# A change to a kernel

A Trainium2 kernel in Tile for eight cores. Each change is traced through the code before it is run; then its result is given, and at the end why.

## The inputs

From the reference program:

~~~python
kernel_name = 'mk_cond_resid_d2_seqx_r2_08221c'
~~~

The reference program's inputs, by name, type and shape, before any split over the cores:

~~~text
x: bfloat16 [4, 1024, 1024]
cond_2048: bfloat16 [4, 1024]
L0_cond_W_emb: bfloat16 [1024, 2048]
L0_cond_b_emb: bfloat16 [2048]
L0_cond_g_norm: bfloat16 [1024]
L0_cond_W_qkv: bfloat16 [1024, 3072]
L0_cond_g_q: bfloat16 [64]
L0_cond_g_k: bfloat16 [64]
L0_cond_W_out: bfloat16 [1024, 1024]
L1_cond_b: bfloat16 [1024]
~~~

## The kernel

This version passes the check below.

~~~python
import concourse.bass as bass
import concourse.tile as tile
from concourse import mybir
from concourse.libnrt import PhysicalAddress, get_dma_mask_from_physical, logical_to_physical_core_id
from concourse.masks import make_identity
BF = mybir.dt.bfloat16
F32 = mybir.dt.float32
A = mybir.AluOpType
AF = mybir.ActivationFunctionType
POOL = mybir.EngineType.Pool
SP = mybir.EngineType.SP
ALL = ("core_a", "core_b", "hbm")
PAIR = ("core_a", "core_b")
def input_shard_spec():
    return {
        "x": (PAIR, None, None),
        "L0_cond_W_emb": (None, ALL),
        "L0_cond_W_out": (None, "hbm"),
        "L1_cond_b": ("hbm",),
    }
def _target(arm, r):
    base = arm.logical - arm.logical % 8
    phys = logical_to_physical_core_id(base + r, arm.node_id_4)
    pa = PhysicalAddress.from_phys(phys, node_id=arm.node_id_4)
    return pa, get_dma_mask_from_physical(arm.pa.phys, phys)
def kernel(tc, ins, outs):
    nc = tc.nc
    x, cond = ins["x"], ins["cond_2048"]
    We, be = ins["L0_cond_W_emb"], ins["L0_cond_b_emb"]
    gn, Wqkv = ins["L0_cond_g_norm"], ins["L0_cond_W_qkv"]
    gq, gk = ins["L0_cond_g_q"], ins["L0_cond_g_k"]
    Wo, b1 = ins["L0_cond_W_out"], ins["L1_cond_b"]
    out = outs[0]
    pieces = [(0, 2), (256, 2), (512, 2), (768, 1), (896, 1)]
    gath = [nc.dram_tensor(f"gath{i}", [8, 128, n, 512], BF, kind="Internal") for i, (_, n) in enumerate(pieces)]
    qb = [(0, 256), (256, 256), (512, 256), (768, 128), (896, 128)]
    sq_blk = [(0, 512), (512, 256), (768, 128), (896, 128)]
    trips = [(0, 0, 4), (1, 0, 4), (2, 0, 4), (3, 0, 4), (4, 0, 3), (4, 3, 4)]
    pid = nc.partition_id()
    half = pid & 1
    ENG = mybir.EngineType
    with (
        tc.sbuf_pool(name="sb", bufs=1) as sb,
        tc.sbuf_pool(name="wk", bufs=2) as wk,
        tc.sbuf_pool(name="pt", bufs=3) as pt,
        tc.psum_pool(name="psS", bufs=2) as psS,
        tc.psum_pool(name="psA", bufs=4) as psA,
        tc.manual_schedule(engines={ENG.PE, ENG.Activation, ENG.DVE, ENG.Pool, ENG.SP}),
    ):
        ident = sb.tile([128, 128], BF, name="ident")
        rows = [sb.tile([128, 128], BF, name=f"rows{i}") for i in range(2)]
        We_s = sb.tile([128, 8, 256], BF, name="We_s")
        xt = [sb.tile([128, 1024], BF, name=f"xt{i}") for i in range(8)]
        W_s = [[sb.tile([128, 8, 256], BF, name=f"W{i}{j}") for j in range(2)] for i in range(2)]
        Wv = sb.tile([128, 8, 512], BF, name="Wv")
        Wo_s = [sb.tile([128, 4, 512], BF, name=f"Wo{i}") for i in range(2)]
        b1_s = sb.tile([128, 512], BF, name="b1_s")
        oT = [sb.tile([128, 4, n], BF, name=f"oT{i}") for i, (_, n) in enumerate(qb)]
        peer = [sb.tile([128, p1 - p0, qb[b][1]], BF, name=f"peer{i}") for i, (b, p0, p1) in enumerate(trips)]
        ssr = sb.tile([128, 8, 2], F32, name="ssr")
        ost = [sb.tile([128, n, 512], BF, name=f"ost{i}") for i, (_, n) in enumerate(pieces)]
        for t in rows:
            nc.vector.memset(t[:], 0.0)
        nc.scalar.dma_start(out=rows[0][0:32, :], in_=cond[:, :].rearrange("b (k c) -> (b k) c", c=128))
        nc.scalar.preload_act_table_set("natural_log_exp_and_others")
        nc.sync.dma_start(out=We_s[:], in_=We[:, :].rearrange("(k p) c -> p k c", p=128))
        nc.scalar.dma_start(out=rows[1][0:16, :], in_=be[:].rearrange("(r c) -> r c", c=128))
        nc.scalar.dma_start(out=rows[1][16:24, :], in_=gn[:].rearrange("(r c) -> r c", c=128))
        for w, g in enumerate((gq, gk)):
            nc.scalar.dma_start(
                out=rows[1][24 + w : 25 + w, :].rearrange("a (d c) -> a d c", d=2),
                in_=g[:].rearrange("(a d c) -> a d c", a=1, d=1).broadcast_to([1, 2, 64]),
            )
        xr = x[0, :, :].rearrange("(n p) d -> p n d", p=128)
        Wr = Wqkv[:, :].rearrange("(k p) c -> p k c", p=128)
        for i in range(4):
            nc.sync.dma_start(out=xt[i][:], in_=xr[:, i, :])
        for w in (1, 0):
            nc.sync.dma_start(out=W_s[w][0][:], in_=Wr[:, :, bass.ds(half * 512 + 1024 * w, 256)])
        for i in range(4, 8):
            nc.sync.dma_start(out=xt[i][:], in_=xr[:, i, :])
        nc.sync.dma_start(out=Wv[:], in_=Wr[:, :, bass.ds(half * 512 + 2048, 512)])
        for w in range(2):
            nc.sync.dma_start(out=W_s[w][1][:], in_=Wr[:, :, bass.ds(half * 512 + 1024 * w + 256, 256)])
        nc.sync.dma_start(
            out=Wo_s[0][:], in_=Wo[bass.ds(half * 512, 512), :].rearrange("(k p) c -> p k c", p=128)
        )
        nc.sync.dma_start(
            out=Wo_s[1][:], in_=Wo[bass.ds(512 - half * 512, 512), :].rearrange("(k p) c -> p k c", p=128)
        )
        nc.sync.dma_start(out=b1_s[:], in_=b1[:].rearrange("(a c) -> a c", a=1).broadcast_to([128, 512]))
        make_identity(nc, ident[:])
        e6 = sb.tile([128, 1], F32, name="e6")
        nc.vector.memset(e6[:], 1e-6)
        with tc.collective(
            replica_groups=[list(range(8))],
            shared_outs=[ssr[:], *[t[:] for t in peer], *[t[:, :, :, :] for t in gath]],
            sems=12,
        ) as cc:
            cps = psA.tile([128, 128], BF, name="cps", tag="acc")
            nc.tensor.transpose(cps[:], rows[0][:], ident[:])
            condT = sb.tile([128, 8, 4], BF, name="condT")
            nc.vector.tensor_copy(condT[:], cps[:, 0:32].rearrange("p (b k) -> p k b", b=4))
            eps = psA.tile([128, 2, 4], F32, name="eps", tag="acc")
            for c in range(2):
                for k in range(8):
                    nc.tensor.matmul(
                        eps[:, c, :],
                        We_s[:, k, 128 * c : 128 * c + 128],
                        condT[:, k, :],
                        start=(k == 0),
                        stop=(k == 7),
                    )
            ssm = sb.tile([128, 2, 4, 2], F32, name="ssm")
            nc.vector.tensor_copy(ssm[:], eps[:].unsqueeze(3).broadcast_to([128, 2, 4, 2]))
            inc = cc.remote_dma_broadcast_einops(
                ssr[:],
                ssm[:].rearrange("p c b d -> p c (b d)"),
                remote_sem=cc.sems[0],
                rearrange="R p c S -> S p R c",
            )
            cc.wait_inc(cc.sems[0], inc, acquire=[ssr[:]])
            vps = psA.tile([128, 128], BF, name="vps", tag="acc")
            nc.tensor.transpose(vps[:], rows[1][:], ident[:])
            vec = sb.tile([128, 26], F32, name="vec")
            ssx = sb.tile([128, 8], F32, name="ssx")
            rx = sb.tile([128, 8], F32, name="rx")
            xnT = sb.tile([128, 8, 1024], BF, name="xnT")
            dg = {}
            KO = (4, 5, 6, 7, 0, 1, 2, 3)
            def x_stats(i):
                scr = wk.tile([128, 1024], BF, name="scr", tag=f"scr{i % 2}", bufs=1)
                if i % 2 == 0:
                    nc.scalar.activation(scr[:], xt[i][:], AF.Square, accum_out=ssx[:, i : i + 1])
                else:
                    nc.vector.scalar_tensor_tensor(
                        scr[:], xt[i][:], 1.0, xt[i][:], A.mult, A.mult, accum_out=ssx[:, i : i + 1]
                    )
            def x_rms(i):
                sl = slice(i, i + 1)
                nc.scalar.activation(rx[:, sl], ssx[:, sl], AF.Ln, scale=1.0 / 1024, bias=e6[:])
                nc.scalar.activation(rx[:, sl], rx[:, sl], AF.Exp, scale=-0.5)
                dg[i] = wk.tile([128, 128], BF, name=f"dg{i}", tag="dg", bufs=8)
                if i % 4 in (1, 2):
                    nc.scalar.activation(dg[i][:], ident[:], AF.Identity, scale=rx[:, sl])
                else:
                    nc.vector.tensor_scalar(dg[i][:], ident[:], rx[:, sl], None, A.mult)
            def x_tr(ps, i, db):
                c = 128 * (i % 4)
                nc.tensor.matmul(
                    ps[:, c : c + 128], xt[i][:, 128 * db : 128 * db + 128], dg[i][:], start=True, stop=True
                )
            def x_mod(ps, th, db):
                dst = xnT[:, db, 512 * th : 512 * th + 512]
                if db % 2 == 0:
                    nc.vector.tensor_scalar(
                        dst, ps, s1[:, db : db + 1], ssb[:, 8 + db : 9 + db], A.mult, A.add
                    )
                else:
                    nc.scalar.activation(
                        dst, ps, AF.Identity, scale=s1[:, db : db + 1], bias=ssb[:, 8 + db : 9 + db]
                    )
            def x_banks(n):
                big = [psS.tile([128, 2, 512], F32, name="psxx", tag="S") for _ in range(2)]
                return [big[i // 2][:, i % 2, :] for i in range(4)] + [
                    psA.tile([128, 512], F32, name="psx", tag="acc")[:] for _ in range(n)
                ]
            x_stats(0)
            x_stats(1)
            nc.vector.tensor_copy(vec[:], vps[:, 0:26])
            x_rms(0)
            x_stats(2)
            x_stats(3)
            for i in range(1, 4):
                x_rms(i)
            ssb = sb.tile([128, 16], F32, name="ssb")
            nc.vector.tensor_tensor(ssb[:], ssr[:].rearrange("p r c -> p (r c)"), vec[:, 0:16], A.add)
            s1 = sb.tile([128, 8], F32, name="s1")
            nc.vector.scalar_tensor_tensor(s1[:], ssb[:, 0:8], 1.0, vec[:, 16:24], A.add, A.mult)
            psx = x_banks(4)
            for i in range(4):
                for db in KO:
                    x_tr(psx[db], i, db)
            for db in KO:
                x_mod(psx[db], 0, db)
            msk = sb.tile([128, 4], BF, name="msk")
            gg = sb.tile([128, 1], F32, name="gg")
            g8 = sb.tile([128, 1], F32, name="g8")
            nc.gpsimd.tensor_tensor(gg[:], vec[:, 24:25], vec[:, 25:26], A.mult)
            nc.gpsimd.tensor_scalar(g8[:], gg[:], 0.125, None, A.mult)
            nc.gpsimd.tensor_tensor(gg[:], gg[:], gg[:], A.mult)
            nc.gpsimd.memset(msk[:], 0.0)
            for hh in range(2):
                sl = slice(64 * hh, 64 * hh + 64)
                nc.gpsimd.memset(msk[sl, hh : hh + 1], 1.0)
                nc.gpsimd.tensor_copy(msk[sl, 2 + hh : 3 + hh], gg[sl, :])
            V = sb.tile([128, 8, 8, 65], BF, name="V")
            nc.gpsimd.memset(V[:, :, :, 64:65], 1.0)
            xpT = sb.tile([128, 4, 1027], BF, name="xpT")
            nc.gpsimd.memset(xpT[:, :, 0:3], 0.0)
            dgc = sb.tile([128, 4, 4, 128], BF, name="dgc")
            wc = sb.tile([128, 4, 4], F32, name="wc")
            def late_consts(m):
                if m == 0:
                    nc.gpsimd.tensor_copy(wc[:], condT[:, bass.ds((nc.gpsimd.partition_id() & 1) * 4, 4), :])
                    nc.gpsimd.tensor_scalar(wc[:, :, 3:4], wc[:, :, 3:4], 1.0, None, A.add)
                for j in range(4):
                    nc.gpsimd.tensor_scalar(dgc[:, m, j, :], ident[:], wc[:, m, j : j + 1], None, A.mult)
                blk = Wo_s[0][:, m, 128 * m : 128 * m + 128]
                nc.gpsimd.tensor_tensor(blk, blk, ident[:], A.add)
            qT = [sb.tile([128, 1024], BF, name=f"qT{p}") for p in range(4)]
            kT = [sb.tile([128, 1024], BF, name=f"kT{p}") for p in range(4)]
            rq = sb.tile([128, 2, 4, 4, 2], BF, name="rq")
            G = sb.tile([128, 2, 4, 4, 2], F32, name="G")
            raw, sq, rb = {}, {}, {}
            def U(p, w, th, late=False):
                ps = psA.tile([128, 512], F32, name="psq", tag="acc")
                for i, k in enumerate(KO):
                    nc.tensor.matmul(
                        ps[:],
                        W_s[w][p // 2][:, k, 128 * (p % 2) : 128 * (p % 2) + 128],
                        xnT[:, k, 512 * th : 512 * th + 512],
                        start=(i == 0),
                        stop=(i == 7),
                    )
                def evac():
                    sq[p, w, th] = wk.tile([128, 512], BF, name="sq", tag="sq", bufs=5)
                    raw[p, w, th] = wk.tile([128, 512], BF, name="raw", tag="raw", bufs=6)
                    nc.scalar.activation(sq[p, w, th][:], ps[:], AF.Square)
                    nc.vector.tensor_copy(raw[p, w, th][:], ps[:])
                if late:
                    return evac
                evac()
            def N1(p, w, th):
                n = 2 if w else 4
                ssq = psA.tile([128, 4, n], F32, name="ssq", tag="acc")
                for i in range(4):
                    nc.tensor.matmul(
                        ssq[:, i, :], sq[p, w, th][:, 128 * i : 128 * i + 128], msk[:, 0:n], start=True, stop=True
                    )
                ln = wk.tile([128, 4, 2], F32, name="ln", tag="ln")
                nc.scalar.activation(ln[:], ssq[:, :, 0:2], AF.Ln, scale=1.0 / 64, bias=e6[:])
                if w:
                    r = wk.tile([128, 4, 2], BF, name="r", tag="r")[:]
                else:
                    r = rq[:, th, p, :, :]
                nc.scalar.activation(r, ln[:], AF.Exp, scale=-0.5)
                if not w:
                    nc.vector.tensor_copy(G[:, th, p, :, :], ssq[:, :, 2:4])
                rb[p, w, th] = wk.tile([128, 4, 2, 64], BF, name="rb", tag="rb", bufs=4)
                nc.gpsimd.tensor_copy(rb[p, w, th][:], r.unsqueeze(3).broadcast_to([128, 4, 2, 64]))
            def N2(p, w, th):
                R = psA.tile([128, 512], F32, name="R", tag="acc")
                for i in range(4):
                    nc.tensor.matmul(
                        R[:, 128 * i : 128 * i + 128], rb[p, w, th][:, i, :, :], ident[:], start=True, stop=True
                    )
                sl = slice(512 * th, 512 * th + 512)
                if w:
                    nc.vector.tensor_tensor(kT[p][:, sl], raw[p, w, th][:], R[:], A.mult)
                else:
                    nc.vector.scalar_tensor_tensor(qT[p][:, sl], raw[p, w, th][:], g8[:], R[:], A.mult, A.mult)
            def VU(t):
                ps = psA.tile([128, 512], F32, name="psv", tag="acc")
                for k in range(8):
                    nc.tensor.matmul(
                        ps[:],
                        xnT[:, k, 128 * t : 128 * t + 128],
                        Wv[:, k, :],
                        start=(k == 0),
                        stop=(k == 7),
                    )
                nc.vector.tensor_copy(V[:, t, :, 0:64], ps[:].rearrange("p (h d) -> p h d", h=8))
            PT = {}
            def S(p, s, kts):
                q0, n = sq_blk[s]
                if (p, s) not in PT:
                    g = {512: 1, 256: 2, 128: 4}[n]
                    t = pt.tile([128, g, 8, 2, n], BF, name="PT", tag="PT")
                    for a in range(g):
                        PT[p + a, s] = t[:, a]
                g = 512 // n
                for k0 in kts[::g]:
                    ps = psS.tile([128, 2, g, n], F32, name="S", tag="S")
                    for j in range(g):
                        for hh in range(2):
                            sl = slice(64 * hh, 64 * hh + 64)
                            nc.tensor.matmul(
                                ps[:, hh, j, :],
                                kT[p][sl, 128 * (k0 + j) : 128 * (k0 + j) + 128],
                                qT[p][sl, q0 : q0 + n],
                                start=True,
                                stop=True,
                            )
                    nc.scalar.activation(
                        PT[p, s][:, k0 : k0 + g, :, :].rearrange("p j h q -> p h j q"), ps[:], AF.Exp
                    )
            def SH(p, b):
                S(p, 0, (2 * b, 2 * b + 1))
            def SQ(p, s, b):
                S(p, s, tuple(range(4 * b, 4 * b + 4)))
            o_t = {}
            def PV(p, b):
                q0, n = qb[b]
                s = max(i for i, (r, _) in enumerate(sq_blk) if r <= q0)
                c0, n = q0 - sq_blk[s][0], n // 128
                o = o_t[p, b] = wk.tile([128, 2, 128], BF, name="o", tag="o", bufs=4)
                for hh in range(2):
                    ps = psA.tile([128, 2, 65], F32, name="pso", tag="acc")
                    for a in range(n):
                        for kt in range(8):
                            nc.tensor.matmul(
                                ps[:, a, :],
                                PT[p, s][:, kt, hh, c0 + 128 * a : c0 + 128 * a + 128],
                                V[:, kt, 2 * p + hh, :],
                                start=(kt == 0),
                                stop=(kt == 7),
                            )
                    rc = wk.tile([128, 2, 1], F32, name="rc", tag="rc")
                    nc.vector.reciprocal(rc[:, 0:n, :], ps[:, 0:n, 64:65])
                    nc.vector.tensor_tensor(
                        o[:, 0:n, 64 * hh : 64 * hh + 64],
                        ps[:, 0:n, 0:64],
                        rc[:, 0:n, :].broadcast_to([128, n, 64]),
                        A.mult,
                    )
            def OT(p, b):
                n = qb[b][1]
                tp = psA.tile([128, 256], BF, name="tp", tag="acc")
                for a in range(n // 128):
                    nc.tensor.transpose(tp[:, 128 * a : 128 * a + 128], o_t[p, b][:, a, :], ident[:])
                nc.vector.tensor_copy(oT[b][:, p, :], tp[:, 0:n])
            def send_o(i):
                b, p0, p1 = trips[i]
                for arm in tc.SwitchCoreId([POOL], n=128):
                    pa, mask = _target(arm, (arm.logical % 8) ^ 1)
                    cc.remote_dma(
                        peer[i][:],
                        oT[b][:, p0:p1, :],
                        remote_sem=cc.sems[1 + i],
                        pid=pa.pnc,
                        routing_id=pa.rid,
                        dma_engine_mask=mask,
                    )
                    cc.wait_inc(cc.sems[1 + i], bin(mask).count("1"), acquire=[peer[i][:]])
            ops = {}
            pe_half = nc.tensor.partition_id() & 1
            def OPa(b, m, np=4):
                t0, n = qb[b]
                ps = ops[b, m] = psA.tile([128, 512], F32, name="psu", tag="acc")
                ms = slice(128 * m, 128 * m + 128)
                for p in range(np):
                    nc.tensor.matmul(ps[:, 0:n], Wo_s[0][:, p, ms], oT[b][:, p, :], start=(p == 0), stop=False)
                for i in range(n // 128):
                    nc.tensor.matmul(
                        ps[:, 128 * i : 128 * i + 128],
                        xt[t0 // 128 + i][:, bass.ds(pe_half * 512 + 128 * m, 128)],
                        ident[:],
                        start=False,
                        stop=False,
                    )
            def OPb(i, m):
                b, p0, p1 = trips[i]
                t0, n = qb[b]
                ps = ops[b, m]
                ms = slice(128 * m, 128 * m + 128)
                for p in range(p0, p1):
                    nc.tensor.matmul(ps[:, 0:n], Wo_s[1][:, p, ms], peer[i][:, p - p0, :], start=False, stop=(p == 3))
                if p1 == 4:
                    nc.vector.tensor_copy(xpT[:, m, 3 + t0 : 3 + t0 + n], ps[:, 0:n])
            def OPc(b, m):
                n = qb[b][1]
                nc.tensor.matmul(
                    ops[b, m][:, 0:n], Wo_s[0][:, 3, 128 * m : 128 * m + 128], oT[b][:, 3, :], start=False, stop=False
                )
            def OP(b, m):
                OPa(b, m)
                OPb(b, m)
            def CV(t):
                for pc, (r0, n) in enumerate(pieces):
                    if r0 <= 128 * t < r0 + 128 * n:
                        break
                i = t - r0 // 128
                ps = psA.tile([128, 512], F32, name="psc", tag="acc")
                t0 = 128 * t
                for m in range(4):
                    for j in range(4):
                        nc.tensor.matmul(
                            ps[:, 128 * m : 128 * m + 128],
                            xpT[:, m, t0 + j : t0 + j + 128],
                            dgc[:, m, j, :],
                            start=(j == 0),
                            stop=(j == 3),
                        )
                nc.vector.tensor_tensor(ost[pc][:, i, :], ps[:], b1_s[:], A.add)
            cva = {}
            def CVV(pc):
                t0 = pieces[pc][0]
                y = cva[pc] = wk.tile([128, 4, 256], BF, name="cvy", tag="cvy", bufs=1)
                acc = wk.tile([128, 2, 256], F32, name="cvacc", tag="cvacc", bufs=1)
                for m in range(4):
                    tap = lambda j: xpT[:, m, t0 + j : t0 + j + 256]
                    a0 = acc[:, m % 2, :]
                    nc.vector.tensor_scalar(a0, tap(0), wc[:, m, 0:1], None, A.mult)
                    for j in range(1, 4):
                        nc.vector.scalar_tensor_tensor(
                            y[:, m, :] if j == 3 else a0, tap(j), wc[:, m, j : j + 1], a0, A.mult, A.add
                        )
            def CVT(pc):
                for i in range(2):
                    ps = psA.tile([128, 512], BF, name="psc", tag="acc")
                    for m in range(4):
                        nc.tensor.transpose(
                            ps[:, 128 * m : 128 * m + 128], cva[pc][:, m, 128 * i : 128 * i + 128], ident[:]
                        )
                    nc.vector.tensor_tensor(ost[pc][:, i, :], ps[:], b1_s[:], A.add)
            def send_out(pc):
                r0, n = pieces[pc]
                orows = out[:, r0 : r0 + 128 * n, :].rearrange("b (i p) (h c) -> b h p i c", p=128, h=2)
                sem = cc.sems[7 + pc]
                for arm in tc.SwitchCoreId([POOL, SP], n=128):
                    r = arm.logical % 8
                    if r:
                        pa, mask = _target(arm, 0)
                        cc.remote_dma(
                            gath[pc][r, :, :, :],
                            ost[pc][:],
                            remote_sem=sem,
                            pid=pa.pnc,
                            routing_id=pa.rid,
                            dma_engine_mask=mask,
                        )
                    else:
                        tot = sum(
                            bin(get_dma_mask_from_physical(_target(arm, k)[0].phys, arm.pa.phys)).count("1")
                            for k in range(1, 8)
                        )
                        nc.sync.dma_start(out=orows[0, 0], in_=ost[pc][:])
                        cc.wait_inc(sem, tot, acquire=[gath[pc][:, :, :, :]])
                        nc.sync.dma_start(out=orows[0, 1], in_=gath[pc][1, :, :, :])
                        for bb in range(1, 4):
                            if n == 1:
                                nc.sync.dma_start(
                                    out=out[bb, r0 : r0 + 128, :].rearrange("p (h c) -> p h c", h=2),
                                    in_=gath[pc][2 * bb : 2 * bb + 2, :, 0, :].rearrange("h p c -> p h c"),
                                )
                            else:
                                for h in range(2):
                                    nc.sync.dma_start(out=orows[bb, h], in_=gath[pc][2 * bb + h, :, :, :])
            e1 = U(0, 1, 0, True)
            e2 = U(0, 0, 0, True)
            e3 = U(1, 1, 0, True)
            for i in range(4, 8):
                x_stats(i)
            x_rms(4)
            x_rms(5)
            x_rms(6)
            x_rms(7)
            e1()
            psx = x_banks(0)
            for db in range(4):
                for i in range(4, 8):
                    x_tr(psx[db], i, db)
            e2()
            e3()
            N1(0, 1, 0)
            N1(0, 0, 0)
            for db in range(4):
                x_mod(psx[db], 1, db)
            def x_late(db):
                ps = psA.tile([128, 512], F32, name="psx", tag="acc")
                for i in range(4, 8):
                    x_tr(ps, i, db)
                x_mod(ps[:], 1, db)
            U(1, 0, 0)
            x_late(4); x_late(5)
            N2(0, 1, 0)
            VU(0)
            N2(0, 0, 0)
            x_late(6); x_late(7)
            VU(1)
            SH(0, 0); U(0, 1, 1); N1(1, 1, 0); N1(1, 0, 0)
            SH(0, 1); U(1, 1, 1); N1(0, 1, 1); N2(1, 1, 0)
            VU(2); N2(0, 1, 1); N2(1, 0, 0)
            SH(0, 2); VU(3); N1(1, 1, 1)
            SH(0, 3); VU(4); U(2, 1, 0); N2(1, 1, 1)
            SH(1, 0); VU(5); N1(2, 1, 0)
            SH(1, 1); U(2, 0, 0); VU(6); N2(2, 1, 0)
            SH(1, 2); U(2, 1, 1); VU(7); N1(2, 0, 0)
            SH(1, 3); N1(2, 1, 1); PV(0, 0); N2(2, 0, 0)
            late_consts(0)
            SH(2, 0); PV(0, 1); U(3, 1, 0); N2(2, 1, 1)
            SH(2, 1); U(3, 0, 0); N1(3, 1, 0); OT(0, 0)
            SH(2, 2); U(3, 1, 1); N1(3, 0, 0); N2(3, 1, 0); OT(0, 1)
            late_consts(1)
            SH(2, 3); PV(1, 0); N1(3, 1, 1); N2(3, 0, 0)
            SH(3, 0); PV(1, 1); N2(3, 1, 1); OT(1, 0)
            late_consts(2)
            SH(3, 1); U(0, 0, 1); OT(1, 1)
            SH(3, 2); U(1, 0, 1); N1(0, 0, 1)
            late_consts(3)
            SH(3, 3); PV(2, 0); U(2, 0, 1); N1(1, 0, 1); N2(0, 0, 1)
            SQ(0, 1, 0); U(3, 0, 1); N1(2, 0, 1); OT(2, 0); N2(1, 0, 1)
            SQ(0, 1, 1); PV(2, 1); PV(3, 0); N1(3, 0, 1); N2(2, 0, 1); OT(2, 1); OT(3, 0)
            send_o(0)
            SQ(1, 1, 0); PV(3, 1); N2(3, 0, 1)
            SQ(1, 1, 1); OP(0, 0); OT(3, 1)
            send_o(1)
            SQ(2, 1, 0); OP(0, 1); PV(0, 2)
            SQ(2, 1, 1); OP(0, 2); OP(0, 3)
            CVV(0)
            SQ(3, 1, 0); OP(1, 0); OT(0, 2); PV(1, 2); OP(1, 1)
            SQ(3, 1, 1); OP(1, 2); OT(1, 2); OP(1, 3)
            CVT(0)
            send_out(0)
            CVV(1)
            SQ(0, 2, 0); PV(2, 2)
            SQ(0, 2, 1)
            SQ(1, 2, 0); OT(2, 2); PV(3, 2)
            SQ(1, 2, 1); CVT(1); OT(3, 2)
            send_o(2)
            send_out(1)
            SQ(2, 2, 0); PV(0, 3)
            SQ(2, 2, 1); OP(2, 0)
            SQ(3, 2, 0); PV(1, 3); OP(2, 1)
            SQ(3, 2, 1); OT(0, 3); OP(2, 2)
            SQ(0, 3, 0); PV(2, 3); OP(2, 3); OT(1, 3)
            CVV(2)
            SQ(0, 3, 1); PV(3, 3); OT(2, 3)
            SQ(1, 3, 0); OT(3, 3)
            send_o(3)
            SQ(1, 3, 1); PV(0, 4)
            SQ(2, 3, 0); CVT(2)
            send_out(2)
            SQ(2, 3, 1); PV(1, 4); OT(0, 4)
            SQ(3, 3, 0); OP(3, 0); OP(3, 1); OT(1, 4)
            SQ(3, 3, 1); PV(2, 4); OP(3, 2); OP(3, 3); OT(2, 4)
            send_o(4)
            OPa(4, 0, 3)
            PV(3, 4)
            CV(6)
            OT(3, 4)
            send_o(5)
            send_out(3)
            for m in range(1, 4):
                OPa(4, m, 3)
            for m in range(4):
                OPc(4, m)
                OPb(4, m)
            for m in range(4):
                OPb(5, m)
            CV(7)
            send_out(4)
~~~

## The check

Each version is built for the chip and then run in the instruction-level simulator with its race detector on. The run must end, and the outputs must be finite and agree with the reference within bounds. A version can fail by a data race, a semaphore race, a deadlock, NaN or inf, wrong values, a read of memory that it has not written, or a refusal by the build. The simulator fills memory that was never written with NaN and refuses most reads of bytes that still belong to an earlier tile. Tile gives a tile its slot at its first write; tiles of one tag take their slots in the order in which the code first writes them, while other ready work may be reordered; a deadlock over slots is found when the kernel is built.

## Change 1, to the kernel above

~~~diff
--- before.py
+++ after.py
@@ -394,18 +394,18 @@
                         )
                 nc.vector.tensor_tensor(ost[pc][:, i, :], ps[:], b1_s[:], A.add)
             cva = {}
-            def CVV(pc):
+            def CVV(pc, m):
                 t0 = pieces[pc][0]
-                y = cva[pc] = wk.tile([128, 4, 256], BF, name="cvy", tag="cvy", bufs=1)
-                acc = wk.tile([128, 2, 256], F32, name="cvacc", tag="cvacc", bufs=1)
-                for m in range(4):
-                    tap = lambda j: xpT[:, m, t0 + j : t0 + j + 256]
-                    a0 = acc[:, m % 2, :]
-                    nc.vector.tensor_scalar(a0, tap(0), wc[:, m, 0:1], None, A.mult)
-                    for j in range(1, 4):
-                        nc.vector.scalar_tensor_tensor(
-                            y[:, m, :] if j == 3 else a0, tap(j), wc[:, m, j : j + 1], a0, A.mult, A.add
-                        )
+                if m == 0:
+                    cva[pc] = wk.tile([128, 4, 256], BF, name="cvy", tag="cvy", bufs=1)
+                acc = wk.tile([128, 256], F32, name="cvacc", tag="cvacc", bufs=2)
+                for j in range(4):
+                    src = xpT[:, m, t0 + j : t0 + j + 256]
+                    if j == 0:
+                        nc.vector.tensor_scalar(acc[:], src, wc[:, m, 0:1], None, A.mult)
+                    else:
+                        dst = cva[pc][:, m, :] if j == 3 else acc[:]
+                        nc.vector.scalar_tensor_tensor(dst, src, wc[:, m, j : j + 1], acc[:], A.mult, A.add)
             def CVT(pc):
                 for i in range(2):
                     ps = psA.tile([128, 512], BF, name="psc", tag="acc")
@@ -414,6 +414,9 @@
                             ps[:, 128 * m : 128 * m + 128], cva[pc][:, m, 128 * i : 128 * i + 128], ident[:]
                         )
                     nc.vector.tensor_tensor(ost[pc][:, i, :], ps[:], b1_s[:], A.add)
+            def OV(b, m):
+                OP(b, m)
+                CVV(b, m)
             def send_out(pc):
                 r0, n = pieces[pc]
                 orows = out[:, r0 : r0 + 128 * n, :].rearrange("b (i p) (h c) -> b h p i c", p=128, h=2)
@@ -501,48 +504,45 @@
             late_consts(3)
             SH(3, 3); PV(2, 0); U(2, 0, 1); N1(1, 0, 1); N2(0, 0, 1)
             SQ(0, 1, 0); U(3, 0, 1); N1(2, 0, 1); OT(2, 0); N2(1, 0, 1)
-            SQ(0, 1, 1); PV(2, 1); PV(3, 0); N1(3, 0, 1); N2(2, 0, 1); OT(2, 1); OT(3, 0)
+            SQ(0, 1, 1); PV(3, 0); PV(2, 1); N1(3, 0, 1); N2(2, 0, 1); OT(3, 0)
             send_o(0)
-            SQ(1, 1, 0); PV(3, 1); N2(3, 0, 1)
-            SQ(1, 1, 1); OP(0, 0); OT(3, 1)
+            SQ(1, 1, 0); OT(2, 1); PV(3, 1); N2(3, 0, 1)
+            SQ(1, 1, 1); OV(0, 0); OT(3, 1)
             send_o(1)
-            SQ(2, 1, 0); OP(0, 1); PV(0, 2)
-            SQ(2, 1, 1); OP(0, 2); OP(0, 3)
-            CVV(0)
-            SQ(3, 1, 0); OP(1, 0); OT(0, 2); PV(1, 2); OP(1, 1)
-            SQ(3, 1, 1); OP(1, 2); OT(1, 2); OP(1, 3)
-            CVT(0)
+            PV(0, 2)
+            SQ(2, 1, 0); OV(0, 1); OT(0, 2)
+            SQ(2, 1, 1); OV(0, 2); PV(1, 2)
+            SQ(3, 1, 0); OV(0, 3); OT(1, 2)
+            SQ(3, 1, 1); OV(1, 0); PV(2, 2)
+            SQ(0, 2, 0); OT(2, 2); CVT(0)
             send_out(0)
-            CVV(1)
-            SQ(0, 2, 0); PV(2, 2)
-            SQ(0, 2, 1)
-            SQ(1, 2, 0); OT(2, 2); PV(3, 2)
-            SQ(1, 2, 1); CVT(1); OT(3, 2)
+            SQ(0, 2, 1); OV(1, 1)
+            SQ(1, 2, 0); PV(3, 2)
+            SQ(1, 2, 1); OV(1, 2); OT(3, 2)
             send_o(2)
+            SQ(2, 2, 0); PV(0, 3)
+            SQ(2, 2, 1); OV(1, 3); OT(0, 3)
+            SQ(3, 2, 0); PV(1, 3)
+            SQ(3, 2, 1); CVT(1); OT(1, 3)
             send_out(1)
-            SQ(2, 2, 0); PV(0, 3)
-            SQ(2, 2, 1); OP(2, 0)
-            SQ(3, 2, 0); PV(1, 3); OP(2, 1)
-            SQ(3, 2, 1); OT(0, 3); OP(2, 2)
-            SQ(0, 3, 0); PV(2, 3); OP(2, 3); OT(1, 3)
-            CVV(2)
-            SQ(0, 3, 1); PV(3, 3); OT(2, 3)
-            SQ(1, 3, 0); OT(3, 3)
+            SQ(0, 3, 0); PV(2, 3); OV(2, 0)
+            SQ(0, 3, 1); PV(3, 3); OT(2, 3); OT(3, 3)
             send_o(3)
-            SQ(1, 3, 1); PV(0, 4)
-            SQ(2, 3, 0); CVT(2)
+            SQ(1, 3, 0); OV(2, 1); PV(0, 4)
+            SQ(1, 3, 1); OV(2, 2)
+            SQ(2, 3, 0); OT(0, 4); OV(2, 3)
+            SQ(2, 3, 1); PV(1, 4)
+            SQ(3, 3, 0); OP(3, 0); OT(1, 4); CVT(2)
             send_out(2)
-            SQ(2, 3, 1); PV(1, 4); OT(0, 4)
-            SQ(3, 3, 0); OP(3, 0); OP(3, 1); OT(1, 4)
-            SQ(3, 3, 1); PV(2, 4); OP(3, 2); OP(3, 3); OT(2, 4)
+            SQ(3, 3, 1); PV(2, 4); OP(3, 1); OT(2, 4)
             send_o(4)
-            OPa(4, 0, 3)
+            OP(3, 2); OP(3, 3)
             PV(3, 4)
             CV(6)
             OT(3, 4)
             send_o(5)
             send_out(3)
-            for m in range(1, 4):
+            for m in range(4):
                 OPa(4, m, 3)
             for m in range(4):
                 OPc(4, m)
~~~

### Trace

1. The diff, hunk by hunk.
 - `CVV(pc, m)`: one column block m per call. `cva[pc]` is made only at m == 0 (tag `cvy`, bufs=1). `acc` becomes [128, 256] F32, tag `cvacc`, bufs=2.
 - `OV(b, m)`: new name. It runs `OP(b, m)` and then `CVV(b, m)`.
 - Schedule: PV/OT/SQ/OP calls are rearranged from `SQ(0, 1, 1)` on, and the CVV work is spread through OV. CVT(0), CVT(1), CVT(2) and the sends move. Tags touched: `acc` (4 banks), `S`, `PT` (3), `o` (4), `rc` (2), `cvy` (1), `cvacc` (2).
 - Tail: `OPa(4, 0, 3)` moves behind CV(6)/OT(3, 4), into `for m in range(4)`.

2. Space and operands. `cvacc` was one slot of 2 × 256 × 4 = 2048 bytes and is now two slots of 1024 bytes. `cvy` is unchanged at 2048 bytes. The DVE operands are the same forms as before: an SBUF BF tap, a [128, 1] F32 scalar from `wc`, and an F32 accumulator. No legality question arises.

3. Are the taps written before they are read? CVV(0, m) reads xpT[:, m, j : j+256] for j = 0..3, columns 0..258. Columns 0..2 come from `nc.gpsimd.memset(xpT[:, :, 0:3], 0.0)`. Columns 3..258 come from OPb(0, m), which OV calls just before. CVV(1, m) reads columns 256..514: 256..258 are from block 0 and 259..514 from OPb(1, m). All four OV(0, m) precede OV(1, 0). CVV(2, m) reads 512..770 in the same way. CV(6) reads 768..898, written by OP(2, m) and OP(3, m), all earlier in the text. The coverage is complete.

4. Are the o and oT operands ready? send_o(0) needs oT[0] for p = 0..3; OT(3, 0) stands on the line before it. send_o(1) needs OT(2, 1) and OT(3, 1), both before it. send_o(2) follows OT(0, 2), OT(1, 2), OT(2, 2), OT(3, 2). send_o(3) follows OT(2, 3) and OT(3, 3), with OT(0, 3) and OT(1, 3) earlier. send_o(4) carries p 0..2 and follows OT(2, 4). Each OP(b, ·) stands after its send_o(b). At most a few `o` tiles are open, within 4.

5. Does `PT` (3 slots) fill up? Tiles in first-write order: (0,0), (1,0), (2,0), (3,0), (p01, s1), (p23, s1), (all, s2), (all, s3). At SQ(2, 1, 0) the sixth is needed; (2,0) and (3,0) were finished by PV(2, 1) and PV(3, 1). At SQ(0, 2, 0) the seventh is needed; PV(3, 1) and PV(1, 2) stand before it. At SQ(0, 3, 0) the eighth is needed; PV(3, 2) stands before it. The textual order always frees a slot first. Each PV also follows its SQ calls: PV(0, 2) comes after SQ(0, 1, 1), and PV(2, 4) after SQ(2, 3, 1).

6. Now `cvy`, with one slot. Where is cva[0] last read, and where is cva[1] first written? The schedule reads:
 `SQ(3, 1, 0); OV(0, 3); OT(1, 2)`
 `SQ(3, 1, 1); OV(1, 0); PV(2, 2)`
 `SQ(0, 2, 0); OT(2, 2); CVT(0)`
 cva[0] is read by the transposes of CVT(0), eight of them, on TensorE. cva[1] is first written inside OV(1, 0), at j == 3, by `dst = cva[pc][:, m, :] if j == 3 else acc[:]`. A slot is taken at first write, so the instructions j = 0..2 can run. The j = 3 write needs the slot of cva[0], which is freed only after CVT(0)'s last transpose. That transpose stands later in the text. In the earlier version CVV(1) stood after CVT(0), so the slot was released first.

7. Can CVT(0) reach its transposes while that write waits? VectorE order as written: evacuation of OP(1, 0), CVV(1, 0) j = 0, 1, 2, 3, then PV(2, 2)'s `nc.vector.reciprocal` and `tensor_tensor` into `o_t[2, 2]`, then OT(2, 2)'s copy, then CVT(0)'s adds. TensorE order: OP(1, 0), PV(2, 2) matmuls, the SQ(0, 2, 0) matmuls, OT(2, 2) transposes, CVT(0) transposes.
 OT(2, 2) does `nc.tensor.transpose(tp[...], o_t[p, b][:, a, :], ident[:])`, and o_t[2, 2] is produced by the DVE instructions behind the waiting j = 3 write. The Trainium skill's PSUM page gives VectorE a strict FIFO queue, and its TensorE page keeps MATMULs in program order, a transpose being one. The circle is: DVE j = 3 write → CVT(0) transposes (PE) → OT(2, 2) transposes (PE, earlier) → o_t[2, 2] (DVE, behind the j = 3 write).

8. Could reordering break the circle? PV(2, 2)'s DVE work does not depend on CVV(1, 0). A scheduler free to hoist it would let OT(2, 2) and CVT(0) go first, and the slot would free. The kernel, however, opens `tc.manual_schedule(engines={ENG.PE, ENG.Activation, ENG.DVE, ENG.Pool, ENG.SP})`, which names both engines of the circle, and the hand interleaving below it makes sense only if written order is kept on them. The body of manual_schedule is not printed; its name and engine set are the evidence. Under kept order no instruction of the circle can move.

9. Is the same pattern repeated for piece 2? CVT(1) is in `SQ(3, 2, 1); CVT(1); OT(1, 3)`, and OV(2, 0) stands on the `SQ(0, 3, 0)` line after it. cva[1] is released before cva[2]'s first write. Only the step from piece 0 to piece 1 is inverted.

10. `cvacc` with bufs=2: each tile is written and read wholly on VectorE within one call, so tile n+2 follows the last read of tile n in that queue. This adds no circle.

11. `acc` at the tail: four OPa(4, m) tiles hold all 4 slots until `OPb(5, m)` evacuates them. Their last earlier neighbours are CV(6) and OT(3, 4), evacuated by DVE without needing the new tiles. OPc needs OT(3, 4), already before. CV(7) comes after the evacuations. Four of four fit.

12. Remote order. On Pool the sequence is send_o(0), send_o(1), send_out(0), send_o(2), send_out(1), send_o(3), send_out(2), send_o(4), send_o(5), send_out(3), send_out(4), as before. Semaphores `cc.sems[1 + i]` and `cc.sems[7 + pc]` keep their indices, and their increments are unchanged.

13. Weighing. Data coverage, PSUM slots, PT slots and semaphores close. The one fault is the single `cvy` slot asked for by CVV(1, 0) before CVT(0) has read its previous tenant, with PE's path to CVT(0) passing through DVE work queued behind that write. With written order kept it is certain on every run and does not depend on timing. The expected form is a slot deadlock found when the kernel is built. The residual doubt is whether the scheduler may lift PV(2, 2)'s VectorE work over the blocked write.

Verdict before the run: it deadlocks (chance of passing: 14 in 100).

### Result

The version deadlocked.

~~~text
concourse.bass_interp.DeadlockException: Deadlock detected!
Tile cvy_2253 (needed by I-2258, InstTensorScalarPtr from kernel.py::408) is waiting for a slot of tag 'cvy' (without tag= or offset=, a tile's tag is its name) of pool 'wk' (bufs=1); all of that tag's slots are held by cvy_1784.
If the tiles on a line above must be live at the same time, raise bufs= for their tag or give some of them another tag.
Core 0, ins I-2278, InstReciprocal from kernel.py::320 deadlocked waiting for instruction I-2258, InstTensorScalarPtr from kernel.py::408 to start in instruction I-2278
Core 0, ins I-2279, InstTensorTensor from kernel.py::321 deadlocked waiting for instruction I-2278, InstReciprocal from kernel.py::320 to complete in instruction I-2279
Core 0, ins I-2298, InstReciprocal from kernel.py::320 deadlocked waiting for instruction I-2279, InstTensorTensor from kernel.py::321 to start in instruction I-2298
Core 0, ins I-2298, InstReciprocal from kernel.py::320 deadlocked waiting for instruction I-2278, InstReciprocal from kernel.py::320 to start in instruction I-2298
Core 0, ins I-2299, InstTensorTensor from kernel.py::321 deadlocked waiting for instruction I-2298, InstReciprocal from kernel.py::320 to complete in instruction I-2299
Core 0, ins I-2312, InstMatmult from kernel.py::331 deadlocked waiting for instruction I-2279, InstTensorTensor from kernel.py::321 to complete in instruction I-2312
Core 0, ins I-2312, InstMatmult from kernel.py::331 deadlocked waiting for instruction I-2299, InstTensorTensor from kernel.py::321 to complete in instruction I-2312
Core 0, ins I-2313, InstMatmult from kernel.py::3
~~~

## Trying a fix

Steps 6 and 7 found it: cvy_2253 is cva[1], cvy_1784 is cva[0], I-2258 is the j == 3 write. I-2278 and I-2279 belong to PV(2, 2), I-2312 to OT(2, 2). The message is cut after I-2313. CVT(0) must precede OV(1, 0).

~~~diff
--- before.py
+++ after.py
@@ -514,6 +514,6 @@
             SQ(2, 1, 1); OV(0, 2); PV(1, 2)
             SQ(3, 1, 0); OV(0, 3); OT(1, 2)
-            SQ(3, 1, 1); OV(1, 0); PV(2, 2)
-            SQ(0, 2, 0); OT(2, 2); CVT(0)
+            SQ(3, 1, 1); CVT(0); OV(1, 0); PV(2, 2)
+            SQ(0, 2, 0); OT(2, 2)
             send_out(0)
             SQ(0, 2, 1); OV(1, 1)
~~~

CVT(0) needs only the four OV(0, m) and b1_s, so its transposes free the one cvy slot before OV(1, 0) asks for it. CVT(1) already precedes OV(2, 0). No bytes are added, and CVT(0)'s two acc tiles are drained by its own adds. Send order stays. A second fault hidden behind the deadlock, in the rearranged tail or the exchanges, remains possible, but the PT, o and acc counts close. Chance of passing: 88 in 100.

The patched version passed the check.

The run confirms the reordering; the patched version was not run on a chip. It cures the slot circle for the check, keeps the per-block `CVV`, and gives up `OP(1, 0)` running ahead of `CVT(0)`. "CVT(0) must precede OV(1, 0)" is too strong: a free slot for `cva[1]`, such as one of the 2048-byte `scr0` and `scr1`, would also serve. "needs only" leaves out `ident` and the `acc` slots.

## Why change 1 failed

The deciding rule is stated under the check: a tile takes its slot at its first write. With one slot and written order kept, the old tile's last reader has to stand before the new tile's first write, unless nothing on the way to that reader is queued behind the write. In the first kernel `CVT(0)` stood before `CVV(1)`, which protected these lines.

On a chip. The build stops while the instructions are being ordered, so no program exists and nothing reaches a chip.

The trace in hindsight. The forecast was right. Steps 6 and 7 decided it and hold. Step 8 rested on the unprinted body of `manual_schedule`; the message settles that doubt, because the VectorE work behind the blocked write was not lifted over it. Step 9 is borne out by the patched version, which leaves the order of `CVT(1)` and `OV(2, 0)` as it was and passes. No second fault showed.

To carry over. When a one-slot tile's writer is moved or split up in a hand-ordered schedule, check for each tile that the previous tenant's last reader stands before the new tile's first write. Where it does not, check that the path to that reader needs nothing queued behind the write.
